# Retimed schedule for the per-row-group finishing steps, the late mixing matmuls, the weight-matmul lag and the ACT/DVE split of squaring

A Trainium2 kernel in raw Bass, reviewed for correctness before it was run.

## The reference

~~~python
import numpy as np
import jax
import jax.numpy as jnp
def _softmax(x, axis=-1):
    return jax.nn.softmax(x, axis=axis)
def _gelu(x):
    return jax.nn.gelu(x, approximate=True)
def _silu(x):
    return jax.nn.silu(x)
def _sigmoid(x):
    return jax.nn.sigmoid(x)
def _layernorm(x, axis=-1, eps=1e-05):
    m = jnp.mean(x, axis=axis, keepdims=True)
    v = jnp.var(x, axis=axis, keepdims=True)
    return (x - m) / jnp.sqrt(v + eps)
def _scatter_add(tgt, idx, src, axis=0):
    return tgt.at[idx].add(src)
def _segment_sum(src, seg, n):
    return jax.ops.segment_sum(src, seg, n)
kernel_name = 'mk_adj_preln_d2_adj_r2_e70964'
def setup_inputs(seed: int=0):
    np.random.seed(seed)
    _w = jnp.asarray
    def _rec_inputs():
        import jax
        import jax.numpy as jnp
        _gk = jax.random.key(seed)
        x = -0.0005207 + 1.001 * jax.random.normal(jax.random.fold_in(_gk, 1), (4096, 128), jnp.float32)
        _a = jax.random.bernoulli(jax.random.fold_in(_gk, 2), 0.00195312, (4096, 4096))
        _a = jnp.logical_or(_a, jnp.swapaxes(_a, -1, -2))
        _a = jnp.logical_or(_a, jnp.eye(4096, dtype=bool))
        _af = _a.astype(jnp.float32)
        _af = _af * jax.random.uniform(jax.random.fold_in(_gk, 3), (4096, 4096), jnp.float32, 0.05, 2.05)
        adj = _af
        return (x, adj)
    x, adj = _rec_inputs()
    def _L0_gnn_setup():
        import jax, jax.numpy as jnp
        import numpy as np
        N = 4096
        D = 128
        CUTOFF = 1.0
        MU = 1.0
        SIGMA = 0.5
        def sensitivity(r, mu, sigma):
            return jnp.exp(-(1.0 / r - 1.0 / mu) ** 2 / (2.0 * sigma * sigma))
        key = jax.random.key(seed)
        k_z, k_d, k_w = jax.random.split(key, 3)
        z = jax.random.normal(k_z, (N, D), dtype=jnp.float32)
        dist_matrix = jax.random.uniform(k_d, (N, N), dtype=jnp.float32) * 2.0 + 0.05
        W = jax.random.normal(k_w, (D, D), dtype=jnp.float32)
        B = jnp.zeros((D,), dtype=jnp.float32)
        return {'z': z, 'dist_matrix': dist_matrix, 'W': W, 'B': B}
    _L0_gnn_all = _L0_gnn_setup()
    _L0_gnn_in = {k: v for k, v in _L0_gnn_all.items() if k in ('W', 'B')}
    del _L0_gnn_all
    def _L1_gnn_setup():
        import jax, jax.numpy as jnp
        import numpy as np
        N = 4096
        D_IN = 128
        D_OUT = 128
        key = jax.random.key(seed)
        k1, k2, k3 = jax.random.split(key, 3)
        x = jax.random.normal(k1, (N, D_IN), dtype=jnp.float32)
        adj = jax.random.uniform(k2, (N, N), dtype=jnp.float32)
        W = jax.random.normal(k3, (D_OUT, D_IN), dtype=jnp.float32) * (1.0 / np.sqrt(D_IN))
        return {'x': x, 'adj': adj, 'W': W}
    _L1_gnn_all = _L1_gnn_setup()
    _L1_gnn_in = {k: v for k, v in _L1_gnn_all.items() if k in ('W',)}
    del _L1_gnn_all
    return {'x': x, 'adj': adj, 'L0_gnn_W': _L0_gnn_in['W'], 'L0_gnn_B': _L0_gnn_in['B'], 'L1_gnn_W': _L1_gnn_in['W']}
def reference(x, adj, L0_gnn_W, L0_gnn_B, L1_gnn_W):
    import jax
    import jax.numpy as jnp
    def _L0_gnn_ref(z, dist_matrix, W, B):
        import jax, jax.numpy as jnp
        import numpy as np
        N = 4096
        D = 128
        CUTOFF = 1.0
        MU = 1.0
        SIGMA = 0.5
        def sensitivity(r, mu, sigma):
            return jnp.exp(-(1.0 / r - 1.0 / mu) ** 2 / (2.0 * sigma * sigma))
        msg = z @ W + B
        sens = sensitivity(dist_matrix, MU, SIGMA)
        weights = jnp.where(dist_matrix < CUTOFF, sens, 0.0)
        return weights @ msg
    def _L1_gnn_ref(x, adj, W):
        import jax, jax.numpy as jnp
        import numpy as np
        N = 4096
        D_IN = 128
        D_OUT = 128
        A_hat = adj + jnp.eye(adj.shape[0], dtype=adj.dtype)
        d_inv_sqrt = jnp.sum(A_hat, axis=1) ** (-0.5)
        A_norm = d_inv_sqrt[:, None] * A_hat * d_inv_sqrt[None, :]
        support = x @ W.T
        out = A_norm @ support
        return jax.nn.relu(out)
    h = jnp.maximum(_layernorm(x, axis=-1), 0.0)
    x = x + _L0_gnn_ref(h, adj, L0_gnn_W, L0_gnn_B)
    h = jnp.maximum(_layernorm(x, axis=-1), 0.0)
    x = x + _L1_gnn_ref(h, adj, L1_gnn_W)
    return x
_drawn_inputs = setup_inputs
def setup_inputs(seed=0):
    import zlib
    import numpy as np
    out = dict(_drawn_inputs(seed))
    spreads = {'L0_gnn_B': (0.0, 0.435)}
    factors = {}
    for name, (base, spread) in spreads.items():
        noise = np.random.default_rng([zlib.crc32(name.encode()), seed]).standard_normal(out[name].shape)
        drawn = base * np.exp(spread * noise) if base else spread * noise
        out[name] = jnp.asarray(drawn.astype(out[name].dtype))
    for name, factor in factors.items():
        out[name] = (out[name] * factor).astype(out[name].dtype)
    return out
~~~

## The kernel before

This version passed the check below.

~~~python
from contextlib import ExitStack
import concourse.bass as bass
from concourse import mybir
P = 128
F32 = mybir.dt.float32
ALU = mybir.AluOpType
ACT = mybir.ActivationFunctionType
AX_X = mybir.AxisListType.X
EPS = 1e-5
CUTOFF = 1.0
LN_GUARD = 2.0 ** -30
G = 8
C4 = 4
Q = 4
B = 32
T = 4
RAW, KEPT, WTS, LATE = 3, 4, 5, 3
LAG = 3
PAIRS = G * C4
UNITS = 2 * PAIRS
ORDER = [[0, 1, 2, 3, 4, 5, 6, 7]]
for turn_row in range(1, G):
    young = turn_row - 1
    ORDER.append([c for c in range(G) if c // 2 != young // 2] + [young ^ 1, young])
def col(u):
    return ORDER[u // G][u % G]
def at_once(u):
    return col(u) < u // G
def spills(u):
    return col(u) >= u // G and (u // G, col(u)) != (G - 1, G - 1)
def spill_count(u):
    return sum(spills(v) for v in range(u % KEPT, u + 1, KEPT))
def once_count(u):
    return sum(at_once(v) for v in range(u + 1))
JOBS = {17: [(0, 0)], 25: [(0, 1)], 28: [(1, 1)],
        33: [(0, 2)], 35: [(1, 2)], 38: [(2, 2)],
        41: [(0, 3)], 43: [(1, 3)], 45: [(2, 3)], 47: [(3, 3)],
        48: [(0, 4)], 49: [(1, 4)], 51: [(2, 4)], 53: [(3, 4)], 55: [(4, 4)],
        56: [(1, 5)], 57: [(2, 5)], 59: [(3, 5)], 61: [(4, 5)], 63: [(5, 5)]}
TAIL = [(2, 6), (3, 6), (4, 6), (5, 6), (6, 6), (0, 5), (0, 6), (1, 6),
        (2, 7), (3, 7), (4, 7), (5, 7), (6, 7), (7, 7), (0, 7), (1, 7)]
IN_TURN = [job for u in sorted(JOBS) for job in JOBS[u]]
LOADED = IN_TURN + [job for job in TAIL if job != (G - 1, G - 1)]
ENDS = [r for r, c in TAIL if c == G - 1]
PE_SUMS = 3
def squared_by_dve(u):
    return u < PE_SUMS * G and u % 2 == 1
def dve_squares(u):
    return sum(squared_by_dve(v) for v in range(u + 1))
def act_squares(u):
    return sum(not squared_by_dve(v) for v in range(u + 1))
def first_job(u):
    return sum(len(JOBS[v]) for v in JOBS if v < u)
def late_slot(j):
    if j < len(IN_TURN):
        return j % LATE
    tail = [(len(IN_TURN) + i) % LATE for i in range(LATE)] + [LATE + i for i in range(2 * RAW)]
    return tail[(j - len(IN_TURN)) % len(tail)]
def slot_before(j):
    return max((i for i in range(j) if late_slot(i) == late_slot(j)), default=None)
def slot_count(j):
    return sum(late_slot(i) == late_slot(j) for i in range(j + 1))
def build(nc, x, adj, w0, b0, w1, out):
    N, D = x.shape
    NT = N // P
    ROWS = N // G
    W = N // (C4 * Q)
    ctx = ExitStack()
    with ctx:
        def sb(name, shape):
            return ctx.enter_context(nc.sbuf_tensor(name, shape, F32))
        def ps(name, shape):
            return ctx.enter_context(nc.psum_tensor(name, shape, F32))
        def sem(name):
            return ctx.enter_context(nc.semaphore(name))
        spill = nc.dram_tensor("adj_t_spill", [G, G, P, T * ROWS], F32, kind="Internal").ap()
        ident = sb("ident", [P, P])
        thirty_second = sb("thirty_second", [P, 1])
        quad_sum = sb("quad_sum", [P, Q, B])
        own_quad = sb("own_quad", [P, T, Q, C4])
        ones = sb("ones", [P, B])
        w0_sb = sb("w0_sb", [D, D])
        w1t = sb("w1t", [D, D])
        b_all = sb("b_all", [P, D])
        x1 = sb("x1", [P, NT, D])
        msg = sb("msg", [P, NT, D])
        support = sb("support", [P, NT, D])
        mixed = sb("mixed", [D, 2, ROWS])
        raw = sb("raw", [P, RAW, 16, W])
        kept = sb("kept", [P, KEPT, T, ROWS])
        late = sb("late", [P, LATE, T, ROWS])
        wt = sb("wt", [P, WTS, T, ROWS])
        x1t = sb("x1t", [D, ROWS])
        hid = sb("hid", [P, T, D])
        hid_t = sb("hid_t", [D, ROWS])
        bn = sb("bn", [P, 8, 6])
        mv = sb("mv", [P, NT, 2])
        var0 = sb("var0", [P, NT])
        rs0 = sb("rs0", [P, NT])
        tmp0 = sb("tmp0", [P, 8])
        bn1 = sb("bn1", [P, T, 6])
        mv1 = sb("mv1", [P, T, 2])
        rowpart = sb("rowpart", [P, 2, T, Q, C4])
        rowown = sb("rowown", [P, T, Q, C4])
        pows = sb("pows", [P, 2, T])
        inv = sb("inv", [P, 2, T])
        tmp1 = sb("tmp1", [P, 2, T])
        scale = sb("scale", [P, T])
        dinv = sb("dinv", [P, NT])
        ones_row = late[0:1, 0, 0, 0:P]
        b_row = late[0:1, 0, 0, P:P + D]
        w1_sb = late[:, 0, 1, 0:D]
        END_SLOT = (UNITS - 4) % KEPT
        mix_end = [kept[:, END_SLOT, i, :] for i in range(2)]
        fin = [kept[:, END_SLOT, 2 + i, :].rearrange("p (a d) -> p a d", a=T) for i in range(2)]
        acc0 = ps("acc0", [D, ROWS])
        side = ps("side", [P, ROWS])
        mix = [ps(f"mix{i}", [D, ROWS]) for i in range(6)]
        once_bank = mix + mix[0:2]
        tail_bank = [acc0, side] + mix[2:] + mix[0:2]
        turn_bank = [mix[2], mix[3]]
        msg_bank = [mix[4], mix[5]]
        sum_bank = [mix[0], mix[3], mix[4]]
        x_loaded = [sem(f"x_loaded{i}") for i in range(C4)]
        w_loaded = sem("w_loaded")
        raw_loaded = [sem(f"raw_loaded{i}") for i in range(RAW)]
        spilled = [sem(f"spilled{i}") for i in range(KEPT)]
        late_loaded = [sem(f"late_loaded{i}") for i in range(LATE + 2 * RAW)]
        out_written = [sem(f"out_written{i}") for i in range(2)]
        ident_zeroed = sem("ident_zeroed")
        ident_done = sem("ident_done")
        ones_done = sem("ones_done")
        quads_done = sem("quads_done")
        small_mm = sem("small_mm")
        small_copied = sem("small_copied")
        bn_done = sem("bn_done")
        mv_done = sem("mv_done")
        var_done = sem("var_done")
        rs_ln = sem("rs_ln")
        rs_exp = sem("rs_exp")
        rs_newton = sem("rs_newton")
        h0_done = sem("h0_done")
        h0_turned = sem("h0_turned")
        h0_t_done = sem("h0_t_done")
        m_multiplied = sem("m_multiplied")
        msg_done = sem("msg_done")
        turned = sem("turned")
        summed = sem("summed")
        cut_done = sem("cut_done")
        ln_done = sem("ln_done")
        inv_done = sem("inv_done")
        square_done = sem("square_done")
        quad_done = sem("quad_done")
        tiles_summed = sem("tiles_summed")
        sums_copied = sem("sums_copied")
        wt_done = sem("wt_done")
        acc0_done = sem("acc0_done")
        once_done = sem("once_done")
        late_done = sem("late_done")
        evicted = sem("evicted")
        quads_summed = sem("quads_summed")
        rows_owned = sem("rows_owned")
        rows_summed = sem("rows_summed")
        x1t_copied = sem("x1t_copied")
        x1_turned = sem("x1_turned")
        x1_done = sem("x1_done")
        stats_done = sem("stats_done")
        moments_done = sem("moments_done")
        hid_done = sem("hid_done")
        pows_done = sem("pows_done")
        pows_ln = sem("pows_ln")
        pows_exp = sem("pows_exp")
        newton = sem("newton")
        scale_done = sem("scale_done")
        hid_turned = sem("hid_turned")
        hid_t_done = sem("hid_t_done")
        sup_multiplied = sem("sup_multiplied")
        sup_done = sem("sup_done")
        mix_copied = sem("mix_copied")
        mix_added = sem("mix_added")
        mix_turned = sem("mix_turned")
        out_summed = sem("out_summed")
        out_relu = sem("out_relu")
        out_done = sem("out_done")
        adj_parts = adj.rearrange("(R e h i) (C q w) -> R h C q i e w", e=16, h=2, i=B, C=C4, q=Q)
        x_parts = x.rearrange("(C q k h i) d -> C h q i k d", C=C4, q=Q, k=T, h=2, i=B)
        out_parts = out.rearrange("(C q k h i) d -> C h q i k d", C=C4, q=Q, k=T, h=2, i=B)
        def late_tile(slot):
            if slot < LATE:
                return late[:, slot]
            half = (slot - LATE) % 2
            return raw[:, (slot - LATE) // 2, half * 8:half * 8 + 8].rearrange("p e w -> p (e w)").rearrange(
                "p (k i) -> p k i", k=T)
        def by_tile(t):
            return t.rearrange("d (q k i) -> d k q i", q=Q, k=T)
        def in_tiles(t):
            return t.rearrange("d (k q i) -> d k q i", k=T, q=Q)
        block = ctx.enter_context(nc.Block())
        @block.sync
        def _(sp):
            def load(n):
                g = n // C4
                if n >= RAW:
                    if n - RAW >= PE_SUMS * C4:
                        sp.wait_ge(summed, n - RAW + 1 - PE_SUMS * C4)
                    sp.wait_ge(turned, 2 * (n - RAW + 1))
                for e in range(0, 16, 4):
                    for q in (0, 2, 1, 3):
                        sp.dma_start(raw[q * B:(q + 1) * B, n % RAW, e:e + 4],
                                     adj_parts[g // 2, g % 2, col(2 * n) // 2, q, :, e:e + 4]
                                     ).then_inc(raw_loaded[n % RAW], 16)
            def load_x(c):
                for h in range(2):
                    for q in range(Q):
                        sp.dma_start(x1[q * B:(q + 1) * B, c * 8 + h * T:c * 8 + h * T + T],
                                     x_parts[c, h, q]).then_inc(x_loaded[c], 16)
            def store(u):
                sp.dma_start(spill[u // G, col(u)],
                             kept[:, u % KEPT].rearrange("p k i -> p (k i)")).then_inc(spilled[u % KEPT], 16)
            sp.dma_start(w0_sb[:], w0).then_inc(w_loaded, 16)
            sp.dma_start(w1_sb, w1).then_inc(w_loaded, 16)
            sp.dma_start(b_row, b0.rearrange("(a d) -> a d", a=1)).then_inc(w_loaded, 16)
            load_x(0)
            load(0)
            load_x(1)
            load(1)
            load_x(2)
            load_x(3)
            load(2)
            for u in range(UNITS):
                if spills(u):
                    sp.wait_ge(turned, u + 1)
                    store(u)
                if u % 2 == 1 and u // 2 + RAW < PAIRS:
                    load(u // 2 + RAW)
            for i, r in enumerate(ENDS):
                sp.wait_ge(out_done, i + 1)
                for q in range(Q):
                    sp.dma_start(out_parts[r // 2, r % 2, q],
                                 fin[i % 2][q * B:(q + 1) * B]).then_inc(out_written[i % 2], 16)
            for i in range(2):
                sp.wait_ge(out_written[i], 64 * (G // 2))
        @block.gpsimd
        def _(pool):
            nc.gpsimd.memset(ident[:], 0.0).then_inc(ident_zeroed, 1)
            nc.gpsimd.memset(ones_row, 1.0)
            nc.gpsimd.memset(ones[:], 1.0)
            nc.gpsimd.memset(thirty_second[:], 1.0 / B).then_inc(ones_done, 1)
            pool.wait_ge(ident_zeroed, 1)
            nc.gpsimd.affine_select(out=ident[:], in_=ident[:], compare_op=ALU.not_equal, fill=1.0, base=0,
                                    pattern=[[-1, P]], channel_multiplier=1).then_inc(ident_done, 1)
            for c in range(1, C4):
                pool.wait_ge(mv_done, c + 1)
                for a in range(c * 8, c * 8 + 8):
                    last = nc.gpsimd.tensor_scalar(support[:, a, :], x1[:, a, :], mv[:, a, 0:1], 0.0,
                                                   ALU.subtract, ALU.max)
                last.then_inc(h0_done, 1)
            for j, (r, c) in enumerate(LOADED):
                slot = late_slot(j)
                u = r * G + ORDER[r].index(c)
                before = slot_before(j)
                if before is not None:
                    pool.wait_ge(late_done, before + 1)
                elif slot >= LATE:
                    last_pair = max(n for n in range(PAIRS) if n % RAW == (slot - LATE) // 2)
                    pool.wait_ge(summed, last_pair + 1 - PE_SUMS * C4)
                    pool.wait_ge(turned, 2 * last_pair + 2)
                pool.wait_ge(spilled[u % KEPT], 16 * spill_count(u))
                pool.dma_start(late_tile(slot).rearrange("p k i -> p (k i)"),
                               spill[r, c]).then_inc(late_loaded[slot], 16)
        @block.tensor
        def _(pe):
            def turn_h0(c):
                pe.wait_ge(h0_done, c + 1)
                if c >= 1:
                    pe.wait_ge(h0_t_done, c)
                for a in range(8):
                    last = nc.tensor.transpose(turn_bank[a // 4][:, (a % 4) * P:(a % 4 + 1) * P],
                                               support[:, c * 8 + a, :], ident[:])
                last.then_inc(h0_turned, 1)
            def multiply_msg(c):
                pe.wait_ge(h0_t_done, c + 1)
                if c >= 1:
                    pe.wait_ge(msg_done, c)
                for a in range(8):
                    src = (hid_t, x1t)[a // 4]
                    last = nc.tensor.matmul(msg_bank[a // 4][:, (a % 4) * P:(a % 4 + 1) * P],
                                            src[:, (a % 4) * P:(a % 4 + 1) * P], w0_sb[:], start=True, stop=True)
                last.then_inc(m_multiplied, 1)
            def multiply_weights(u):
                first, last = u % G == 0, u % G == G - 1
                pe.wait_ge(wt_done, u + 1)
                if u < G and u % 2 == 0:
                    pe.wait_ge(msg_done, u // 2 + 1)
                if first and u >= G:
                    pe.wait_ge(x1t_copied, u // G)
                for k in range(T):
                    mm = nc.tensor.matmul(acc0[:], msg[:, col(u) * T + k, :], wt[:, u % WTS, k, :],
                                          start=(first and k == 0), stop=(last and k == T - 1))
                mm.then_inc(acc0_done, 1)
            def mix_once(u):
                g, c = u // G, col(u)
                pe.wait_ge(turned, u + 1)
                if c == g - 1:
                    pe.wait_ge(sup_done, g)
                first = [v for v in range(g * G, g * G + G) if at_once(v)][0] == u
                if first and g >= 6:
                    pe.wait_ge(evicted, g - 5)
                for k in range(T):
                    mm = nc.tensor.matmul(once_bank[g][:], support[:, c * T + k, :], kept[:, u % KEPT, k, :],
                                          start=(first and k == 0), stop=False)
                mm.then_inc(once_done, 1)
            def mix_late(j, bank, start, stop):
                r, c = LOADED[j]
                slot = late_slot(j)
                pe.wait_ge(late_loaded[slot], 16 * slot_count(j))
                for k in range(T):
                    mm = nc.tensor.matmul(bank[:], support[:, c * T + k, :], late_tile(slot)[:, k, :],
                                          start=(start and k == 0), stop=(stop and k == T - 1))
                mm.then_inc(late_done, 1)
            def sum_tiles(u):
                pe.wait_ge(turned, u + 1)
                bank = sum_bank[u // G]
                for k in range(T):
                    mm = nc.tensor.matmul(bank[k * B:(k + 1) * B, :], ones[:], kept[:, u % KEPT, k, :],
                                          start=(u % G == 0), stop=(u % G == G - 1))
                mm.then_inc(tiles_summed, 1)
            def turn_sums(g):
                pe.wait_ge(sums_copied, g + 1)
                for a in range(T):
                    mm = nc.tensor.matmul(side[:, a:a + 1], hid_t[:, a * P:(a + 1) * P], thirty_second[:],
                                          start=True, stop=True)
                mm.then_inc(quads_summed, 1)
            def sum_quads(g):
                pe.wait_ge(summed, C4 * (g + 1 - PE_SUMS))
                if g == PE_SUMS:
                    pe.wait_ge(quads_done, 2)
                nc.tensor.matmul(side[:, 0:T * Q * C4], quad_sum[:].rearrange("p q i -> p (q i)"),
                                 rowpart[:, g % 2].rearrange("p a q c -> p (a q c)"),
                                 start=True, stop=True).then_inc(quads_summed, 1)
            def turn_x1(g):
                pe.wait_ge(x1t_copied, g + 1)
                pe.wait_ge(rows_owned, g + 1)
                for a in range(T):
                    last = nc.tensor.transpose(side[:, a * P:(a + 1) * P], x1t[:, a * P:(a + 1) * P], ident[:])
                last.then_inc(x1_turned, 1)
            def turn_hid(g):
                pe.wait_ge(hid_done, g + 1)
                for a in range(T):
                    last = nc.tensor.transpose(side[:, a * P:(a + 1) * P], hid[:, a, :], ident[:])
                last.then_inc(hid_turned, 1)
            def multiply_support(g):
                pe.wait_ge(hid_t_done, g + 1)
                for a in range(T):
                    mm = nc.tensor.matmul(side[:, a * P:(a + 1) * P], hid_t[:, a * P:(a + 1) * P], w1t[:],
                                          start=True, stop=True)
                mm.then_inc(sup_multiplied, 1)
            pe.wait_ge(ident_done, 1)
            pe.wait_ge(ones_done, 1)
            pe.wait_ge(w_loaded, 48)
            nc.tensor.matmul(side[:, 0:D], ones_row, b_row, start=True, stop=True)
            nc.tensor.transpose(side[:, D:2 * D], w1_sb, ident[:]).then_inc(small_mm, 1)
            pe.wait_ge(small_copied, 1)
            for u in range(UNITS):
                g, idx = u // G, u % G
                if g == 0 and idx % 2 == 0:
                    turn_h0(idx // 2)
                    multiply_msg(idx // 2)
                if 1 <= g <= PE_SUMS and idx == 2:
                    turn_sums(g - 1)
                if g > PE_SUMS and idx == 1:
                    sum_quads(g - 1)
                if g < PE_SUMS:
                    sum_tiles(u)
                if at_once(u) and idx < G - 1 and not (g >= 6 and idx == 0):
                    mix_once(u)
                if g >= 1 and idx == 3:
                    turn_x1(g - 1)
                if g >= 1 and idx == 5:
                    turn_hid(g - 1)
                if u >= LAG:
                    multiply_weights(u - LAG)
                if g >= 1 and idx == 6:
                    multiply_support(g - 1)
                for i, (r, c) in enumerate(JOBS.get(u, [])):
                    mix_late(first_job(u) + i, mix[r], r == 0 and c == 0, (r, c) in ((0, 4), (1, 5)))
                if g >= 6 and idx == 0:
                    mix_once(u)
                if g >= 1 and idx == G - 1:
                    mix_once(u)
            def turn_out(i):
                r = ENDS[i]
                if r >= 2:
                    pe.wait_ge(mix_copied, i + 1)
                else:
                    pe.wait_ge(mix_added, i - 5)
                for a in range(T):
                    last = nc.tensor.transpose(tail_bank[r][:, a * P:(a + 1) * P], mix_end[i % 2][:, a * P:(a + 1) * P],
                                               ident[:])
                last.then_inc(mix_turned, 1)
            ended = 0
            loads = len(IN_TURN)
            for t, (r, c) in enumerate(TAIL):
                if t == 0:
                    sum_quads(G - 1)
                if t < LAG:
                    multiply_weights(UNITS - LAG + t)
                if t == 4:
                    turn_x1(G - 1)
                if t == 5:
                    turn_hid(G - 1)
                if t == 6:
                    multiply_support(G - 1)
                if (r, c) == (1, 6):
                    pe.wait_ge(sup_done, G)
                if c == G - 1 and r == 2:
                    pe.wait_ge(sup_done, G)
                if (r, c) == (G - 1, G - 1):
                    for k in range(T):
                        mm = nc.tensor.matmul(tail_bank[r][:], support[:, c * T + k, :],
                                              kept[:, (UNITS - 2) % KEPT, k, :], start=False, stop=(k == T - 1))
                    mm.then_inc(late_done, 1)
                else:
                    mix_late(loads, tail_bank[r], (r, c) in ((0, 5), (1, 6)), c == G - 1)
                    loads += 1
                if c == G - 1:
                    ended += 1
                    if ended >= 2:
                        turn_out(ended - 2)
            turn_out(G - 1)
        @block.scalar
        def _(act):
            def log(u):
                v = wt[:, u % WTS]
                act.wait_ge(cut_done, u + 1)
                nc.scalar.activation(v, v, ACT.Ln, bias=LN_GUARD).then_inc(ln_done, 1)
            def invert(u):
                v = wt[:, u % WTS]
                act.wait_ge(ln_done, u + 1)
                nc.scalar.activation(v, v, ACT.Exp, scale=-1.0).then_inc(inv_done, 1)
            def square(u):
                v = wt[:, u % WTS]
                act.wait_ge(inv_done, u + 1)
                nc.scalar.activation(v, v, ACT.Square, bias=-1.0).then_inc(square_done, 1)
            def weigh(u):
                v = wt[:, u % WTS]
                if squared_by_dve(u):
                    act.wait_ge(quad_done, dve_squares(u))
                    nc.scalar.activation(v, v, ACT.Exp, scale=-2.0, bias=-2.0).then_inc(wt_done, 1)
                else:
                    act.wait_ge(square_done, act_squares(u))
                    nc.scalar.activation(v, v, ACT.Exp, scale=-2.0).then_inc(wt_done, 1)
            def copy_sums(g):
                act.wait_ge(tiles_summed, G * (g + 1))
                if g == 0:
                    act.wait_ge(m_multiplied, C4)
                else:
                    act.wait_ge(sup_multiplied, g)
                nc.scalar.copy(in_tiles(hid_t[:]), by_tile(sum_bank[g][:])).then_inc(sums_copied, 1)
            def std_rows(c):
                v = slice(c * 8, c * 8 + 8)
                act.wait_ge(var_done, c + 1)
                nc.scalar.activation(rs0[:, v], var0[:, v], ACT.Ln).then_inc(rs_ln, 1)
                act.wait_ge(rs_ln, c + 1)
                nc.scalar.activation(rs0[:, v], rs0[:, v], ACT.Exp, scale=-0.5).then_inc(rs_exp, 1)
            def copy_h0(c):
                act.wait_ge(h0_turned, c + 1)
                if c >= 1:
                    act.wait_ge(m_multiplied, c)
                nc.scalar.copy(hid_t[:], turn_bank[0][:])
                nc.scalar.copy(x1t[:], turn_bank[1][:]).then_inc(h0_t_done, 1)
            def copy_x1t(g):
                act.wait_ge(acc0_done, (g + 1) * G)
                nc.scalar.copy(in_tiles(x1t[:]), by_tile(acc0[:])).then_inc(x1t_copied, 1)
            def log_pows(g):
                act.wait_ge(pows_done, g + 1)
                nc.scalar.activation(inv[:], pows[:], ACT.Ln).then_inc(pows_ln, 1)
            def exp_pows(g):
                act.wait_ge(pows_ln, g + 1)
                nc.scalar.activation(inv[:], inv[:], ACT.Exp, scale=-0.5).then_inc(pows_exp, 1)
            def copy_hid(g):
                act.wait_ge(hid_turned, g + 1)
                nc.scalar.copy(hid_t[:], side[:]).then_inc(hid_t_done, 1)
            def evict(r):
                act.wait_ge(late_done, IN_TURN.index((r, r + 4)) + 1)
                nc.scalar.copy(mixed[:, r], mix[r][:]).then_inc(evicted, 1)
            nc.scalar.preload_act_table_set("natural_log_exp_and_others")
            act.wait_ge(small_mm, 1)
            nc.scalar.copy(w1t[:], side[:, D:2 * D])
            nc.scalar.copy(b_all[:], side[:, 0:D]).then_inc(small_copied, 1)
            std_rows(0)
            copy_h0(0)
            for u in range(UNITS):
                g, idx = u // G, u % G
                log(u)
                if u >= 1 and not squared_by_dve(u - 1):
                    square(u - 1)
                if g >= 1 and idx == 4:
                    log_pows(g - 1)
                invert(u)
                if g >= 1 and idx == 2:
                    copy_x1t(g - 1)
                if u >= 1:
                    weigh(u - 1)
                if g == 0 and idx in (1, 3, 5):
                    std_rows((idx + 1) // 2)
                    copy_h0((idx + 1) // 2)
                if 1 <= g <= PE_SUMS and idx == 1:
                    copy_sums(g - 1)
                if g >= 6 and idx == 0:
                    evict(g - 6)
                if g >= 1 and idx == 4:
                    exp_pows(g - 1)
                    copy_hid(g - 1)
            square(UNITS - 1)
            weigh(UNITS - 1)
            copy_x1t(G - 1)
            log_pows(G - 1)
            copy_hid(G - 1)
            exp_pows(G - 1)
            for i, r in enumerate(ENDS):
                if r >= 2:
                    if i == 0:
                        act.wait_ge(once_done, once_count(UNITS - 1))
                    act.wait_ge(late_done, len(IN_TURN) + TAIL.index((r, G - 1)) + 1)
                    if i >= 2:
                        act.wait_ge(mix_turned, i - 1)
                    nc.scalar.copy(in_tiles(mix_end[i % 2]), by_tile(tail_bank[r][:])).then_inc(mix_copied, 1)
        @block.vector
        def _(dve):
            def turn(u):
                n, h = u // 2, col(u) % 2
                if u % 2 == 0:
                    dve.wait_ge(raw_loaded[n % RAW], 256 * (n // RAW + 1))
                if u >= KEPT:
                    v = u - KEPT
                    if spills(v):
                        dve.wait_ge(spilled[v % KEPT], 16 * spill_count(v))
                    if at_once(v):
                        dve.wait_ge(once_done, once_count(v))
                dst = kept[:, u % KEPT].rearrange("p k (e i) -> p e k i", i=B)
                src = raw[:, n % RAW].rearrange("p e (k h i) -> p e k h i", k=T, h=2)[:, :, :, h, :]
                nc.vector.transpose(dst, src).then_inc(turned, 1)
            def row_sum(n):
                g, jp = n // C4, n % C4
                if g >= PE_SUMS + 2 and jp == 0:
                    dve.wait_ge(quads_summed, g - 1)
                dst = rowpart[:, g % 2, :, :, jp].rearrange("p a q -> p q a")
                src = raw[:, n % RAW].rearrange("p (q a) w -> p q a w", q=Q)
                nc.vector.tensor_reduce(dst, src, AX_X, ALU.add).then_inc(summed, 1)
            def cut(u):
                v = kept[:, u % KEPT]
                dve.wait_ge(turned, u + 1)
                if u >= WTS:
                    dve.wait_ge(acc0_done, u - WTS + 1)
                nc.vector.scalar_tensor_tensor(out=wt[:, u % WTS], in0=v, scalar=CUTOFF, in1=v, op0=ALU.is_lt,
                                               op1=ALU.mult).then_inc(cut_done, 1)
            def quad(u):
                v = wt[:, u % WTS]
                dve.wait_ge(inv_done, u + 1)
                nc.vector.scalar_tensor_tensor(out=v, in0=v, scalar=-2.0, in1=v, op0=ALU.add,
                                               op1=ALU.mult).then_inc(quad_done, 1)
            def newton_step(y, a, tmp, done, before):
                nc.vector.tensor_tensor(tmp, y, y, ALU.mult).then_inc(done, 1)
                dve.wait_ge(done, before + 1)
                nc.vector.scalar_tensor_tensor(out=tmp, in0=tmp, scalar=-0.5, in1=a, op0=ALU.mult,
                                               op1=ALU.mult).then_inc(done, 1)
                dve.wait_ge(done, before + 2)
                nc.vector.scalar_tensor_tensor(out=y, in0=tmp, scalar=1.5, in1=y, op0=ALU.add,
                                               op1=ALU.mult).then_inc(done, 1)
            def take_moments(c):
                dve.wait_ge(x_loaded[c], 128)
                for a in range(8):
                    last = nc.vector.bn_stats(bn[:, a, :], x1[:, c * 8 + a, :])
                last.then_inc(bn_done, 1)
                dve.wait_ge(bn_done, c + 1)
                for a in range(8):
                    last = nc.vector.bn_aggr(mv[:, c * 8 + a, :], bn[:, a, :])
                last.then_inc(mv_done, 1)
                dve.wait_ge(mv_done, c + 1)
                nc.vector.tensor_scalar(var0[:, c * 8:c * 8 + 8], mv[:, c * 8:c * 8 + 8, 1], EPS, None,
                                        ALU.add).then_inc(var_done, 1)
                if c == 0:
                    for a in range(8):
                        last = nc.vector.tensor_scalar(support[:, a, :], x1[:, a, :], mv[:, a, 0:1], 0.0,
                                                       ALU.subtract, ALU.max)
                    last.then_inc(h0_done, 1)
            def invert_std(c):
                dve.wait_ge(rs_exp, c + 1)
                newton_step(rs0[:, c * 8:c * 8 + 8], var0[:, c * 8:c * 8 + 8], tmp0[:], rs_newton, 3 * c)
            def make_msg(c):
                dve.wait_ge(m_multiplied, c + 1)
                dve.wait_ge(rs_newton, 3 * c + 3)
                if c == 0:
                    dve.wait_ge(small_copied, 1)
                for a in range(8):
                    n = c * 8 + a
                    last = nc.vector.scalar_tensor_tensor(out=msg[:, n, :],
                                                          in0=msg_bank[a // 4][:, (a % 4) * P:(a % 4 + 1) * P],
                                                          scalar=rs0[:, n:n + 1], in1=b_all[:], op0=ALU.mult,
                                                          op1=ALU.add)
                last.then_inc(msg_done, 1)
            def make_quads():
                dve.wait_ge(ident_done, 1)
                quads = ident[:].rearrange("p (q i) -> p q i", q=Q)
                for q in range(Q):
                    nc.vector.tensor_reduce(quad_sum[:, q], ident[:].rearrange("p (q i) -> p i q", q=Q), AX_X, ALU.add)
                for a in range(T):
                    for c in range(C4):
                        last = nc.vector.tensor_reduce(own_quad[:, a, :, c:c + 1], quads, AX_X, ALU.add)
                last.then_inc(quads_done, 2)
            def own_rows(g):
                dve.wait_ge(quads_summed, g + 1)
                if g >= 1:
                    dve.wait_ge(newton, 3 * g)
                if g < PE_SUMS:
                    nc.vector.tensor_copy(pows[:, 0, :], side[:, 0:T]).then_inc(rows_owned, 1)
                    dve.wait_ge(rows_owned, g + 1)
                    return
                if g == PE_SUMS:
                    dve.wait_ge(quads_done, 2)
                nc.vector.tensor_tensor(rowown[:], side[:, 0:T * Q * C4].rearrange("p (a q c) -> p a q c", a=T, q=Q),
                                        own_quad[:], ALU.mult).then_inc(rows_owned, 1)
                dve.wait_ge(rows_owned, g + 1)
                nc.vector.tensor_reduce(pows[:, 0, :], rowown[:].rearrange("p a q c -> p a (q c)"), AX_X,
                                        ALU.add).then_inc(rows_summed, 1)
            def make_x1(g):
                rows = x1[:, g * T:(g + 1) * T, :]
                dve.wait_ge(x1_turned, g + 1)
                nc.vector.tensor_tensor(rows, side[:].rearrange("p (a d) -> p a d", a=T), rows,
                                        ALU.add).then_inc(x1_done, 1)
                dve.wait_ge(x1_done, g + 1)
                for a in range(T):
                    last = nc.vector.bn_stats(bn1[:, a, :], x1[:, g * T + a, :])
                last.then_inc(stats_done, 1)
                dve.wait_ge(stats_done, g + 1)
                for a in range(T):
                    last = nc.vector.bn_aggr(mv1[:, a, :], bn1[:, a, :])
                last.then_inc(moments_done, 1)
                dve.wait_ge(moments_done, g + 1)
                for a in range(T):
                    last = nc.vector.tensor_scalar(hid[:, a, :], x1[:, g * T + a, :], mv1[:, a, 0:1], 0.0,
                                                   ALU.subtract, ALU.max)
                last.then_inc(hid_done, 1)
                if g >= PE_SUMS:
                    dve.wait_ge(rows_summed, g + 1 - PE_SUMS)
                nc.vector.tensor_scalar(pows[:, 0, :], pows[:, 0, :], 1.0, None, ALU.add)
                nc.vector.tensor_scalar(pows[:, 1, :], mv1[:, :, 1], EPS, None, ALU.add).then_inc(pows_done, 1)
            def make_support(g):
                dve.wait_ge(pows_exp, g + 1)
                newton_step(inv[:], pows[:], tmp1[:], newton, g * 3)
                dve.wait_ge(newton, g * 3 + 3)
                nc.vector.tensor_copy(dinv[:, g * T:(g + 1) * T], inv[:, 0, :])
                nc.vector.tensor_tensor(scale[:], inv[:, 0, :], inv[:, 1, :], ALU.mult).then_inc(scale_done, 1)
                dve.wait_ge(scale_done, g + 1)
                dve.wait_ge(sup_multiplied, g + 1)
                for a in range(T):
                    last = nc.vector.tensor_scalar(support[:, g * T + a, :], side[:, a * P:(a + 1) * P],
                                                   scale[:, a:a + 1], None, ALU.mult)
                last.then_inc(sup_done, 1)
            take_moments(0)
            for u in range(UNITS):
                g, idx = u // G, u % G
                turn(u)
                if g < PE_SUMS:
                    cut(u)
                    if u >= 1 and squared_by_dve(u - 1):
                        quad(u - 1)
                elif u >= 1 and squared_by_dve(u - 1):
                    quad(u - 1)
                if idx % 2 == 1 and g >= PE_SUMS:
                    row_sum(u // 2)
                if g == 0 and idx % 2 == 0:
                    invert_std(idx // 2)
                    if idx < 6:
                        take_moments(idx // 2 + 1)
                    if idx == 2:
                        make_quads()
                elif g == 0:
                    make_msg(idx // 2)
                if g >= 1 and idx == 3:
                    own_rows(g - 1)
                if g >= PE_SUMS:
                    cut(u)
                if g >= 1 and idx == 4:
                    make_x1(g - 1)
                if g >= 1 and idx == 7:
                    make_support(g - 1)
            own_rows(G - 1)
            make_x1(G - 1)
            make_support(G - 1)
            def finish(i):
                r = ENDS[i]
                rows = slice(r * T, r * T + T)
                dve.wait_ge(mix_turned, i + 1)
                if i >= 2:
                    dve.wait_ge(out_written[i % 2], 64 * (i // 2))
                nc.vector.tensor_tensor(fin[i % 2], tail_bank[r][:].rearrange("p (a d) -> p a d", a=T),
                                        support[:, rows, :], ALU.add).then_inc(out_summed, 1)
                dve.wait_ge(out_summed, i + 1)
                for a in range(T):
                    last = nc.vector.tensor_scalar(fin[i % 2][:, a, :], fin[i % 2][:, a, :],
                                                   dinv[:, r * T + a:r * T + a + 1], 0.0, ALU.mult, ALU.max)
                last.then_inc(out_relu, 1)
                dve.wait_ge(out_relu, i + 1)
                nc.vector.tensor_tensor(fin[i % 2], fin[i % 2], x1[:, rows, :], ALU.add).then_inc(out_done, 1)
            def add_mixed(i):
                r = ENDS[i]
                dve.wait_ge(late_done, len(IN_TURN) + TAIL.index((r, G - 1)) + 1)
                dve.wait_ge(mix_turned, i - 1)
                dve.wait_ge(evicted, 2)
                nc.vector.tensor_tensor(in_tiles(mix_end[i % 2]), by_tile(tail_bank[r][:]), by_tile(mixed[:, r]),
                                        ALU.add).then_inc(mix_added, 1)
            for i, r in enumerate(ENDS):
                if r < 2:
                    add_mixed(i)
                if i >= 1:
                    finish(i - 1)
            finish(G - 1)
_INS = ["x", "adj", "L0_gnn_W", "L0_gnn_B", "L1_gnn_W"]
def kernel(**inputs):
    import numpy as _np
    import concourse.bacc as _bacc
    from concourse import mybir as _mybir
    from concourse.bass_utils import run_bass_kernel_spmd as _run
    nc = _bacc.Bacc("TRN2", target_bir_lowering=False, num_devices=1)
    arrays, args = {}, []
    for name in _INS:
        a = _np.ascontiguousarray(inputs[name])
        arrays[f"in_{name}_dram"] = a
        args.append(nc.dram_tensor(f"in_{name}_dram", a.shape, _mybir.dt.from_np(a.dtype), kind="ExternalInput").ap())
    shape = inputs["x"].shape
    args.append(nc.dram_tensor("out_0_dram", shape, _mybir.dt.float32, kind="ExternalOutput").ap())
    build(nc, *args)
    r = _run(nc, [arrays], core_ids=[0])
    return r.results[0]["out_0_dram"]
~~~

## The change

The change shortens the chain that turns a finished row group into its `support` block. The weight matmuls trail by two units instead of three, and for early groups the steps from `copy_x1t` to `make_support` move one or two units forward through the `STEPS` table. With `support` ready sooner, the spilled adjacency blocks in `JOBS` are multiplied earlier, so less work piles up near the end. DVE also takes fewer squares in the first group, and `make_quads` moves ahead of the main loop.

~~~diff
--- before.py
+++ after.py
@@ -14,9 +14,9 @@
 Q = 4
 B = 32
 T = 4
 RAW, KEPT, WTS, LATE = 3, 4, 5, 3
-LAG = 3
+LAG = 2
 PAIRS = G * C4
 UNITS = 2 * PAIRS
 ORDER = [[0, 1, 2, 3, 4, 5, 6, 7]]
 for turn_row in range(1, G):
@@ -31,21 +31,26 @@
 def spill_count(u):
     return sum(spills(v) for v in range(u % KEPT, u + 1, KEPT))
 def once_count(u):
     return sum(at_once(v) for v in range(u + 1))
-JOBS = {17: [(0, 0)], 25: [(0, 1)], 28: [(1, 1)],
-        33: [(0, 2)], 35: [(1, 2)], 38: [(2, 2)],
-        41: [(0, 3)], 43: [(1, 3)], 45: [(2, 3)], 47: [(3, 3)],
-        48: [(0, 4)], 49: [(1, 4)], 51: [(2, 4)], 53: [(3, 4)], 55: [(4, 4)],
-        56: [(1, 5)], 57: [(2, 5)], 59: [(3, 5)], 61: [(4, 5)], 63: [(5, 5)]}
+JOBS = {15: [(0, 0)], 22: [(0, 1)], 23: [(1, 1)],
+        30: [(0, 2)], 31: [(1, 2)], 33: [(2, 2)],
+        38: [(0, 3)], 39: [(1, 3)], 41: [(2, 3)], 43: [(3, 3)],
+        46: [(0, 4)], 47: [(1, 4)], 49: [(2, 4)], 51: [(3, 4)], 53: [(4, 4)],
+        55: [(1, 5)], 57: [(2, 5)], 59: [(3, 5)], 61: [(4, 5)], 63: [(5, 5)]}
 TAIL = [(2, 6), (3, 6), (4, 6), (5, 6), (6, 6), (0, 5), (0, 6), (1, 6),
         (2, 7), (3, 7), (4, 7), (5, 7), (6, 7), (7, 7), (0, 7), (1, 7)]
 IN_TURN = [job for u in sorted(JOBS) for job in JOBS[u]]
 LOADED = IN_TURN + [job for job in TAIL if job != (G - 1, G - 1)]
 ENDS = [r for r, c in TAIL if c == G - 1]
 PE_SUMS = 3
 def squared_by_dve(u):
-    return u < PE_SUMS * G and u % 2 == 1
+    return u < PE_SUMS * G and u % (4 if u < G else 2) == (3 if u < G else 1)
+EARLY_TURNS = 5
+STEPS = {"own_rows": (2, 3), "copy_x1t": (1, 2), "turn_x1": (2, 3), "make_x1": (3, 4), "copy_hid": (3, 4),
+         "turn_hid": (4, 5), "multiply_support": (5, 6), "make_support": (5, 7), "sum_quads": (1, 1)}
+def step_at(g, idx, name):
+    return g >= 1 and idx == STEPS[name][g >= EARLY_TURNS]
 def dve_squares(u):
     return sum(squared_by_dve(v) for v in range(u + 1))
 def act_squares(u):
     return sum(not squared_by_dve(v) for v in range(u + 1))
@@ -365,24 +370,24 @@
                 g, idx = u // G, u % G
                 if g == 0 and idx % 2 == 0:
                     turn_h0(idx // 2)
                     multiply_msg(idx // 2)
-                if 1 <= g <= PE_SUMS and idx == 2:
-                    turn_sums(g - 1)
-                if g > PE_SUMS and idx == 1:
+                if g > PE_SUMS and step_at(g, idx, "sum_quads"):
                     sum_quads(g - 1)
+                if step_at(g, idx, "turn_hid"):
+                    turn_hid(g - 1)
+                if step_at(g, idx, "multiply_support"):
+                    multiply_support(g - 1)
                 if g < PE_SUMS:
                     sum_tiles(u)
                 if at_once(u) and idx < G - 1 and not (g >= 6 and idx == 0):
                     mix_once(u)
-                if g >= 1 and idx == 3:
+                if 1 <= g <= PE_SUMS and step_at(g, idx, "sum_quads"):
+                    turn_sums(g - 1)
+                if step_at(g, idx, "turn_x1"):
                     turn_x1(g - 1)
-                if g >= 1 and idx == 5:
-                    turn_hid(g - 1)
                 if u >= LAG:
                     multiply_weights(u - LAG)
-                if g >= 1 and idx == 6:
-                    multiply_support(g - 1)
                 for i, (r, c) in enumerate(JOBS.get(u, [])):
                     mix_late(first_job(u) + i, mix[r], r == 0 and c == 0, (r, c) in ((0, 4), (1, 5)))
                 if g >= 6 and idx == 0:
                     mix_once(u)
@@ -404,9 +409,9 @@
                 if t == 0:
                     sum_quads(G - 1)
                 if t < LAG:
                     multiply_weights(UNITS - LAG + t)
-                if t == 4:
+                if t == 3:
                     turn_x1(G - 1)
                 if t == 5:
                     turn_hid(G - 1)
                 if t == 6:
@@ -494,25 +499,24 @@
                 g, idx = u // G, u % G
                 log(u)
                 if u >= 1 and not squared_by_dve(u - 1):
                     square(u - 1)
-                if g >= 1 and idx == 4:
-                    log_pows(g - 1)
                 invert(u)
-                if g >= 1 and idx == 2:
+                if step_at(g, idx, "copy_x1t"):
                     copy_x1t(g - 1)
                 if u >= 1:
                     weigh(u - 1)
                 if g == 0 and idx in (1, 3, 5):
                     std_rows((idx + 1) // 2)
                     copy_h0((idx + 1) // 2)
-                if 1 <= g <= PE_SUMS and idx == 1:
+                if 1 <= g <= PE_SUMS and idx == 0:
                     copy_sums(g - 1)
                 if g >= 6 and idx == 0:
                     evict(g - 6)
-                if g >= 1 and idx == 4:
+                if step_at(g, idx, "copy_hid"):
+                    log_pows(g - 1)
+                    copy_hid(g - 1)
                     exp_pows(g - 1)
-                    copy_hid(g - 1)
             square(UNITS - 1)
             weigh(UNITS - 1)
             copy_x1t(G - 1)
             log_pows(G - 1)
@@ -658,8 +662,9 @@
                     last = nc.vector.tensor_scalar(support[:, g * T + a, :], side[:, a * P:(a + 1) * P],
                                                    scale[:, a:a + 1], None, ALU.mult)
                 last.then_inc(sup_done, 1)
             take_moments(0)
+            make_quads()
             for u in range(UNITS):
                 g, idx = u // G, u % G
                 turn(u)
                 if g < PE_SUMS:
@@ -673,19 +678,17 @@
                 if g == 0 and idx % 2 == 0:
                     invert_std(idx // 2)
                     if idx < 6:
                         take_moments(idx // 2 + 1)
-                    if idx == 2:
-                        make_quads()
                 elif g == 0:
                     make_msg(idx // 2)
-                if g >= 1 and idx == 3:
-                    own_rows(g - 1)
                 if g >= PE_SUMS:
                     cut(u)
-                if g >= 1 and idx == 4:
+                if step_at(g, idx, "own_rows"):
+                    own_rows(g - 1)
+                if step_at(g, idx, "make_x1"):
                     make_x1(g - 1)
-                if g >= 1 and idx == 7:
+                if step_at(g, idx, "make_support"):
                     make_support(g - 1)
             own_rows(G - 1)
             make_x1(G - 1)
             make_support(G - 1)
~~~

## The check

The check is the build for the chip, then a run in the instruction-level simulator with its race detector on. The run must end, and the outputs must be finite and agree with the reference within bounds. The ways it can end:

A. it passes
B. a data race: two accesses to the same memory (SBUF, PSUM or DRAM) that nothing orders, a PSUM bank conflict among them
C. a semaphore race: a wait that different increments can meet, or an increment or clear that is not ordered with a wait and can change what the wait sees
D. deadlock or hang: instructions wait on each other for ever, whether the build finds the cycle, the simulator stops, or the run times out
E. NaN or inf turns up in an output or on the way
F. wrong values: finite, but they differ from the reference by more than the check allows
G. a read of memory that was never written or still holds another tile's data, or an access out of bounds
H. the build refuses the kernel: no space, an operand or instruction that the hardware rules do not allow, or a check of the builder such as low-precision accumulation
I. the chip stops the program with an error

## The review, before the run

**`side` bank.** This is the most reused bank.
- `turn_sums`/`sum_quads` → `own_rows` is ordered by `quads_summed`, and → `turn_x1` by `rows_owned` and `x1t_copied`.
- → `make_x1` is ordered by `x1_turned`, → `turn_hid` by `hid_done`, → `copy_hid` by `hid_turned`, → `multiply_support` by `hid_t_done`, and → `make_support` by `sup_multiplied`.
- The next group's first write comes after PE's `pe.wait_ge(sup_done, g)` in `mix_once` at idx 7. Safe.

**LAG = 2.** `copy_x1t(g-1)` at ACT idx 1 needs `acc0_done` 8g. PE issues `multiply_weights(8g-1)` at idx 1, fed by `weigh(8g-1)` at ACT idx 0. `multiply_weights(8g)` at idx 2 waits for `x1t_copied`. `cut(u)` waits for `acc0_done` u-4, which PE reaches at unit u-3. No cycle.

**Finishing steps.**
- For g < 5, ACT at idx 3 stalls in `copy_hid` until PE's `turn_hid` at idx 4. PE only needs `weigh(8g+1)`, already issued at ACT idx 2, and `make_x1` from DVE idx 3.
- For g ≥ 5 the same chain sits one unit later. No cycle.

**Squares.** DVE now squares units 3, 7, 9, 11, …, 23. `dve_squares`/`act_squares` and both loops use the same predicate, so the counts agree.

**`hid_t` and sum banks.** `copy_sums` at idx 0 waits for `tiles_summed` and for `m_multiplied` or `sup_multiplied`. `mix[0]` is restarted at unit 15, after `turn_sums(0)` at unit 9 waited for `sums_copied`. Safe.

**Late slots and tail.** Pool waits for `late_done` of the previous user of each slot. `turn_x1(7)` at t = 3 follows `multiply_weights(63)` at t = 1. Safe.

**`support` read by `mix_late`: least trusted.** `mix_late(r, c)` reads `support[:, c * T + k, :]`, written by `make_support(c)` on DVE, but waits only for `late_loaded[slot]`. The explicit `sup_done` wait for block c is in `mix_once` at unit (c+1, idx 7). That call comes after the `JOBS` loop within its iteration. Every job in the old table came after that unit. Several new ones do not:

- Unit 15 (0,0) and units 22/23 (0,1), (1,1): `sum_tiles(u)` first waits for `turned` u+1. DVE issues that `turn` after `make_support` at idx 5. Ordered indirectly.
- Unit 30 (0,2): `sum_tiles` has stopped (g = 3), and `col(30)` is 3, so there is no `mix_once`. The remaining engine wait is `multiply_weights(28)`, `wt_done` ≥ 29. ACT's `weigh(28)` follows `log(29)`, which needs `cut(29)`. DVE issues `cut(29)` before `make_support(2)` in the same iteration. Nothing orders the read of block 2 after its write.
- Unit 31 (1,2): `wt_done` ≥ 30 implies `cut(30)`, after `make_support(2)`. Ordered.
- Units 38/39: `mix_once(38)` waits for `turned` 39, after `make_support(3)`. Ordered.
- Unit 46 (0,4): worse. For g = 5, `STEPS["make_support"]` gives idx 7, so `make_support(4)` is in DVE unit 47. PE issues `multiply_support(4)` and then this `mix_late` in unit 46, with no wait for DVE's scaling between them. It may read the `h0` that Pool left in block 4.
- Unit 47 (1,4): `wt_done` ≥ 46 implies only `cut(46)`. `sup_done` 5 is awaited later, in `mix_once(47)`. Unordered.
- Unit 55 (1,5): `make_support(5)` is DVE unit 55, and the wait for `sup_done` 6 again follows the job. Unordered.

The DMA path adds no edge. Pool's load of (0,2) waits for `late_done` 1 and an old spill count; the load of (0,4) waits for `late_done` 8. Neither depends on the needed `make_support`.

DVE writes and PE reads of the same SBUF bytes of `support` are therefore unordered, first at unit 30. With the detector on, this should be reported before any comparison of values. Without a report, stale `h0` in rows of groups 0 and 1 would give wrong numbers.

Numerics, shapes and operand rules are unchanged.

Chances: A 3%, B 89%, C 1%, D 2%, E 0.5%, F 3.5%, G 0.5%, H 0.3%, I 0.2%.

Forecast: B.

## The result

The version failed with a data race.

~~~text
RaceCondition: Single-core race (core 0)
READ(support) without proper synchronization with prior op WRITE(support) which is DVE instruction #285, but this READ is only synchronized with DVE instructions through #279.
Prior Instruction I-3050 : DVE TensorScalarPtr wait:S[sup_multiplied]>=3 out=[dt.float32@support_set+1024:[[4096, 128], [1, 128]]] in=[dt.float32@side_set:[[512, 128], [1, 128]], dt.float32@scale_set:[[4, 128], [1, 1]]] op0=AluOpType.mult reverse0=False op1=AluOpType.bypass reverse1=False apply_transpose=False is_tensor_scalar_addr=False is_scalar_tensor_tensor=False is_tensor_tensor_scan=False negate_second_output=False 
Current Instruction I-1366 :  PE Matmult wait:S[late_loaded0]>=32 out=[dt.float32@mix0_set:[[512, 128], [1, 512]]] in=[dt.float32@late_set:[[6144, 128], [1, 512]], dt.float32@support_set+1024:[[4096, 128], [1, 128]]] start_tensor_calc=False stop_tensor_calc=False tile_size=(128, 128) tile_position=(0, 0) 
~~~

## The repair

A later version passed the same check. Against the failing version:

~~~diff
--- before.py
+++ after.py
@@ -319,6 +319,7 @@
                 r, c = LOADED[j]
                 slot = late_slot(j)
                 pe.wait_ge(late_loaded[slot], 16 * slot_count(j))
+                pe.wait_ge(sup_done, c + 1)
                 for k in range(T):
                     mm = nc.tensor.matmul(bank[:], support[:, c * T + k, :], late_tile(slot)[:, k, :],
                                           start=(start and k == 0), stop=(stop and k == T - 1))
@@ -417,8 +418,6 @@
                 if t == 6:
                     multiply_support(G - 1)
                 if (r, c) == (1, 6):
-                    pe.wait_ge(sup_done, G)
-                if c == G - 1 and r == 2:
                     pe.wait_ge(sup_done, G)
                 if (r, c) == (G - 1, G - 1):
                     for k in range(T):
~~~

## Which parts matter

Each of these was run through the same check:

- only the part of the repair at lines 322 to 322 (from `for k in range(T):`) of the failing version: passed the check
- only the part of the repair at lines 420 to 421 (from `pe.wait_ge(sup_done, G)`) of the failing version: failed with a data race, as before

## Why

**The two instructions in the message.** `support` has rows of 32 × 128 = 4096 elements, so `support_set+1024` is index 8, which is `c * T + k` with c = 2 and k = 0.

- The writer waits on `sup_multiplied` >= 3. That makes it the a = 0 `tensor_scalar` of `make_support(2)`.
- The reader waits on `late_loaded0` >= 32, which is the second use of slot 0, and its bank is `mix0`. In the new table (0, 2) is job j = 3, with slot 3 % 3 = 0 and `slot_count` 2. So the reader is `mix_late` for (0, 2), placed by `JOBS` at unit 30.

**The fault.** `mix_late` reads `support[:, c * T + k, :]` and waits only for `pe.wait_ge(late_loaded[slot], 16 * slot_count(j))`. That semaphore speaks for the adjacency tile, not for `support`. PE's explicit wait for a finished block c, up to c = 6, is `pe.wait_ge(sup_done, g)` in `mix_once`, at idx 7 of row c + 1.

For block 2 that is unit 31. In unit 31 it also comes after the `JOBS` loop. The old table ran (0, 2) at unit 33, behind that wait. The new `30: [(0, 2)]` runs ahead of it.

**What PE is ordered after at unit 30.**

- `sum_tiles` has stopped, since g = 3. `col(30)` is 3, so there is no `mix_once`.
- `multiply_weights(28)` waits for `wt_done` >= 29. ACT's `weigh(28)` follows `log(29)`, which waits for `cut(29)`.
- In DVE's unit 29, `cut(29)` comes before `make_support(2)`: `STEPS` puts that at idx 5 for g < 5, and the loop body calls `cut(u)` first.

After `cut(29)`, DVE issues three Newton instructions, `tensor_copy` to `dinv`, the `scale` product, and then the first `support` write. That write is the sixth. The tool's numbers, #279 and #285, are six apart. So #279 is `cut(29)` if waits carry no number of their own; the message gives that number but does not print the instruction.

**The repair.** The added `pe.wait_ge(sup_done, c + 1)` in `mix_late` removes the fault. `make_support(g)` increments `sup_done` once, on its last write (`last.then_inc(sup_done, 1)`). The value c + 1 therefore means block c is complete. This is a real producer-to-consumer edge, so it is a cure and does not merely quiet the detector. Alone, this part passed the check.

It adds no cycle at the tightest place. At unit 46, PE waits for `make_support(4)`, which DVE reaches in unit 47. `multiply_support(4)`, which that step needs, precedes the wait in PE's order. `cut(47)` needs `acc0_done` 43, which PE gave at unit 44.

Removing the `c == G - 1 and r == 2` wait has nothing to do with the fault. Alone, it failed with a data race as before. That wait is redundant even in the failing version: (1, 6) precedes (2, 7) in `TAIL` and already waits for `sup_done` G. The (1, 6) wait must stay, because `tail_bank[1]` is `side`, which `make_support(7)` reads, and the new wait asks only for 7 there.

**Not settled.** The run names one race. By the same tracing, (0, 4) at unit 46, (1, 4) at unit 47 and (1, 5) at unit 55 were also unordered. No run shows them reported separately (not run). Nothing shows whether PE would in fact have read before DVE wrote, or how far the output would be off.

## On a chip

It could do harm on a chip. The architecture page of the Trainium skill says the engines run in parallel and synchronize only through semaphores, and by the code an early PE read would take the `h0` values that Pool left in block 2, giving wrong sums with no error. Whether the timing would actually let PE get there first is not shown.

## The review in hindsight

The review was right, on the letter and on the place. It listed each job that no longer comes after the explicit `sup_done` wait in `mix_once` and asked which wait on PE implies that `make_support(c)` is done. The deciding step was unit 30: "DVE issues `cut(29)` before `make_support(2)` in the same iteration." The tool's gap between #279 and #285 fits that exactly.

It also cleared units 15, 22, 23, 31, 38 and 39 by indirect edges instead of condemning every moved job, which is how it could name unit 30 as first. Its other three places (units 46, 47 and 55) follow from the code, but no run reported them separately. No real flaw shows in the steps the runs can test.

## What to carry to other kernels

When a consumer is moved earlier in a static schedule, list every operand it reads and find the wait that covers each one. An operand with no wait of its own may have been protected only by a wait elsewhere that used to come first in the same engine's order. Trace indirect edges to the exact instruction on the producing engine: being ordered after one step of an iteration says nothing about a later step of it. A wait on the producer's own counter, placed inside the consuming helper, goes with the call wherever the table puts it. At each place, check that the producer does not itself need a later instruction of the waiting engine, since that would deadlock.
